# A change to a kernel

A Trainium2 kernel in raw Bass. Each change is traced through the code before it is run; then its result is given, and at the end why.

## The inputs

From the reference program:

~~~python
kernel_name = 'mk_flamingo_gated_d2_seqx_r8_112fb4'
~~~

The reference program's inputs, by name, type and shape:

~~~text
x: float32 [64, 64, 128]
ctx_1024: float32 [64, 64, 128]
g_xattn: float32 [2]
g_ffn: float32 [2]
L0_xattn_wq: float32 [128, 128]
L0_xattn_wk: float32 [128, 128]
L0_xattn_wv: float32 [128, 128]
L0_xattn_wo_w: float32 [128, 128]
L0_xattn_wo_b: float32 [128]
L0_ffn_gate_w: float32 [64, 128]
L0_ffn_gate_bias: float32 [64]
L0_ffn_Wg: float32 [64, 88, 128]
L0_ffn_Wu: float32 [64, 88, 128]
L0_ffn_Wd: float32 [64, 128, 88]
L0_ffn_Sg: float32 [176, 128]
L0_ffn_Su: float32 [176, 128]
L0_ffn_Sd: float32 [128, 176]
L1_xattn_W_q: float32 [128, 128]
L1_xattn_b_q: float32 [128]
L1_xattn_W_k: float32 [128, 128]
L1_xattn_b_k: float32 [128]
L1_xattn_W_v: float32 [128, 128]
L1_xattn_b_v: float32 [128]
L1_xattn_W_o: float32 [128, 128]
L1_xattn_b_o: float32 [128]
L1_ffn_Wg: float32 [128, 8]
L1_ffn_W1: float32 [8, 128, 512]
L1_ffn_b1: float32 [8, 512]
L1_ffn_W2: float32 [8, 512, 128]
L1_ffn_b2: float32 [8, 128]
~~~

## The kernel

This version passes the check below. Parts that the changes do not touch are left out, as marked.

~~~python
import numpy as np
from contextlib import ExitStack
import concourse.bass as bass
from concourse import mybir
ALU = mybir.AluOpType
ACT = mybir.ActivationFunctionType
AX = mybir.AxisListType
F32 = mybir.dt.float32
F32R = mybir.dt.float32r
BF16 = mybir.dt.bfloat16
I32 = mybir.dt.int32
U32 = mybir.dt.uint32
P = 128
BATCH, SEQ, D = 64, 64, 128
TOK = BATCH * SEQ
# ... lines 16 to 19 left out
GTOK = GB * SEQ
# ... lines 21 to 26 stand in the diff
RSCALE = 2.5
WROW = 2 * I0 + P
TILES = TOK // P
TOPK0 = 8
HALVES = 2
HGROUPS = GROUPS // HALVES
HTILES = TILES // HALVES
CAP = TOK // HALVES + P
BLOCKS = TOK // HALVES * TOPK0 // P + E0
# ... lines 36 to 39 left out
NB = 4
SHB = TILES // 2
HRTB = BLOCKS // NB
RTB = HALVES * HRTB
NBT = SHB + RTB
# ... lines 45 to 53 stand in the diff
FIRST_SHIFT = 8
# ... lines 55 to 62 left out
FC = F1 // P
W1C, W2C, W2B, W1ROW = F1 + FC, F1 + FC, 2 * F1 + FC, 2 * F1 + FC + P
# ... lines 65 to 68 left out
RT1 = HALVES * BATCHES1
# ... lines 70 to 75 stand in the diff
def constants():
# ... lines 77 to 122 left out
def build(nc, A, out):
    x_dram = A["x"].rearrange("b s d -> (b s) d").rearrange("(t p) d -> p t d", p=P)
    out_dram = out.rearrange("b s d -> (b s) d").rearrange("(t p) d -> p t d", p=P)
    with ExitStack() as ctx:
        def sb(name, shape, dt=F32):
            return ctx.enter_context(nc.sbuf_tensor(name, shape, dt))
        def sem(name):
            return ctx.enter_context(nc.semaphore(name))
        bank = [ctx.enter_context(nc.psum_tensor(f"bank{i}", [P, 512], F32)) for i in range(8)]
# ... lines 132 to 142 left out
        cst = sb("cst", [P, C_END])
# ... lines 144 to 146 left out
        blk = sb("blk", [P, B_END])
        lei = sb("lei", [P, P], BF16)
        ones = sb("ones", [P, P], BF16)
        base = sb("base", [P, HALVES, E0], BF16)
# ... lines 151 to 156 left out
        wxflat = wx[:].rearrange("p e w -> p (e w)")
        wcopy = sb("wcopy", [P, WRING, W1C])
        xg1 = sb("xg1", [P, XR, NB, P])
        xgT1 = sb("xgT1", [P, 2, NB, P])
        yb1 = sb("yb1", [P, YR, NB, P])
# ... lines 162 to 173 left out
        gscale = sb("gscale", [P, 1])
        nblk = sb("nblk", [P, 4, HALVES])
        wtot = sb("wtot", [P, TILES])
        gates = sb("gates", [P, 4])
# ... lines 178 to 180 left out
        blk1 = sb("blk1", [P, K_END])
        base1 = sb("base1", [P, HALVES, E1], BF16)
# ... lines 183 to 198 left out
        wqk = sb("wqk", [P, 2, 2 * P])
        wv = sb("wv", [P, P])
        wo = sb("wo", [P, P])
        wr = sb("wr", [P, E0])
        brow = sb("brow", [P, 2, P])
        bcol = sb("bcol", [P, 3])
# ... lines 205 to 214 left out
        with nc.sbuf_tensor("arena", [P, 6144], F32) as arena:
# ... lines 216 to 227 left out
            hT1 = arena[:, 0:WRING * F1].rearrange("p (r c n) -> p r c n", r=WRING, c=FC)
# ... lines 229 to 250 left out
        rank = sb("rank", [P, 16])
        masked = sb("masked", [P, 2 * E0])
        top8 = sb("top8", [P, 2, 8])
        rest = sb("rest", [P, 2 * E0])
        wsel = sb("wsel", [P, 2 * E0])
        wsum = sb("wsum", [P, 2])
        s_const, s_ffw, s_out = sem("const_loaded"), sem("mixture_loaded"), sem("out_stored")
        s_wexp, s_pad = sem("experts_loaded"), sem("pads_zeroed")
        s_tail, s_scat = [[sem(f"{n}{h}") for h in range(HALVES)] for n in ("tails_zeroed", "rows_scattered")]
        s_load = [sem(f"rows_loaded{i}") for i in range(XR)]
        s_store = [sem(f"rows_stored{i}") for i in range(YR)]
        s_gath = [sem(f"rows_gathered{i}") for i in range(4)]
        b_xt, b_xtc, b_gu, b_act, b_h = sem("blk_xt"), sem("blk_xt_copied"), sem("blk_gate_up"), sem("blk_act"), sem("blk_hid")
        b_ht, b_htc, b_y, b_yc = sem("blk_ht"), sem("blk_ht_copied"), sem("blk_down"), sem("blk_y_copied")
# ... lines 265 to 271 stand in the diff
        l_y, l_yc, l_comb = sem("late_down"), sem("late_y_copied"), sem("late_combined")
# ... lines 273 to 279 stand in the diff
                "lg", "lg_read", "sig", "route", "chain")
            names += (
                ("tanh", "k_read", "k_added", "q_read"),
# ... lines 283 to 288 left out
        layers = [layer_semaphores(0), layer_semaphores(1)]
        block = ctx.enter_context(nc.Block())
        def has_group(j):
            return [0 <= j - lag < GROUPS for lag in range(LAGS)]
        def registers(eng, table, at, n, top):
            _, values = nc.values_load_multi_w_load_instructions(
# ... lines 295 to 297 left out
        def slots(step, steps):
            for j in range(steps):
# ... lines 300 to 332 stand in the diff
                for half in range(2):
# ... lines 334 to 364 left out
            def load_rows(m):
                if m >= XR:
                    sp.wait_ge(b_xt, SHB + m - XR + 1)
# ... lines 368 to 376 stand in the diff
                for i in range(DUMMIES):
# ... lines 378 to 390 left out
            for m in range(RTB):
                if m == HRTB:
                    sp.wait_ge(s_tail[1], E0 * 16)
                    sp.wait_ge(s_scat[1], HTILES * TOPK0 * 16)
# ... lines 395 to 400 stand in the diff
                zero_late_tails(h)
                sp.wait_ge(l_tab, (3, 6)[h])
                sp.wait_ge(s_tail[h], (E0 + E1) * 16)
                sp.wait_ge(s_scat[h], HTILES * (TOPK0 + TOPK1) * 16)
                for m in range(h * BATCHES1, (h + 1) * BATCHES1):
                    load_late_rows(m)
            for t in range(0, TILES, FTILES):
                sp.wait_ge(l_comb, (t + FTILES) * TOPK1)
# ... lines 409 to 415 stand in the diff
        STORED1 = [[STORED[1][u] + ((h * BATCHES1 - u + YR - 1) // YR) * 16 for u in range(YR)] for h in range(1, HALVES + 1)]
        @block.tensor
        def _(pe):
# ... lines 419 to 433 stand in the diff
                        pe.wait_ge(S["q_done"], M + 1)
                        pe.wait_ge(S["k_masked"], M + 1)
                        if M:
                            pe.wait_ge(S["probs"], M * 4)
# ... lines 438 to 455 left out
                    def turn(u):
# ... lines 457 to 509 left out
                    def back_attn():
                        pe.wait_ge(S["o_done"], B * 2 + 2)
                        if f:
                            pe.wait_ge(S["v_masked"], F + 1)
                        else:
                            pe.wait_ge(S["resid"], B)
                            pe.wait_ge(keyed, K * (1, 2)[L])
                        for t in range(2):
# ... lines 518 to 523 stand in the diff
                            mm = pe.matmul(w1[:, t * P:(t + 1) * P], ones1[:], row, start=False, stop=True, skip_group_check=True)
                        mm.then_inc(S["y"], 1)
                    def back_turn():
                        pe.wait_ge(S["xn2"], R + 1)
                        for t in range(2):
                            mm = pe.transpose(w3[:, t * P:(t + 1) * P], xn2all[:, R * 2 + t, :], ident)
                        mm.then_inc(S["x2t"], 1)
                    def back_logits():
                        pe.wait_ge(S["x2t_copied"], R + 1)
                        for t in range(2):
                            mm = pe.matmul(w3[:, 2 * P + t * EL:2 * P + (t + 1) * EL], ysb[:, t * P:(t + 1) * P], wr[:, 0:EL], start=True, stop=True)
                        mm.then_inc(S["lg"], 1)
                    def rank_rows():
# ... lines 537 to 549 left out
                        pe.matmul(out, ones[:], bases[:, h, :].unsqueeze(1).to_broadcast([P, 2, EL]), start=False, stop=False, skip_group_check=True)
                        mm = pe.matmul(out[:, EL:2 * EL], ones[:], mask[:, K % 4, 0, :], start=False, stop=True, skip_group_check=True)
# ... lines 552 to 557 stand in the diff
                    if r: back_logits()
                    if f: project_v()
                    if v: values(0); turn(1)
# ... lines 561 to 567 left out
                    if v: values(2); turn(3)
                    if m: shift(2)
                    if f: project_q()
# ... lines 571 to 577 stand in the diff
                    return pe.matmul(w[0:E1, 0:1], total1[:, h, :], ones[:, 0:1], start=True, stop=True, skip_group_check=True)
                if part == 1:
                    pe.wait_ge(l_nb, h * 7 + 5)
                    pe.matmul(w[0:E1, 1:2], blk[0:E1, B_LE:B_LE + E1], nblk1[0:E1, 2, h:h + 1], start=True, stop=True, skip_group_check=True)
                    return pe.matmul(w[:, 128:128 + E1], nblkP1[:, h, :], blk[0:E1, B_LT:B_LT + E1], start=True, stop=True, skip_group_check=True)
                pe.wait_ge(l_nb, h * 7 + 7)
                pe.matmul(w[0:1, 192:192 + BLOCKS1], one[0:E1, 0:1], ends1[:, h, :], start=True, stop=True, skip_group_check=True)
                return pe.matmul(w[0:1, 256:256 + BLOCKS1], nblk1[0:E1, 3, h:h + 1], ends1[:, h, :], start=True, stop=True, skip_group_check=True)
# ... lines 586 to 605 left out
            def experts():
                pe.wait_ge(s_wexp, N_EXP)
                ident = cst[:, C_ID:C_ID + P]
                offsets = {}
# ... lines 610 to 665 left out
                for n in range(NBT):
                    turn_hidden(n)
                    if n + 1 < NBT: gate_up(n + 1)
                    if n + 2 < NBT: turn_rows(n + 2)
# ... lines 670 to 686 stand in the diff
                    if i % NB == 0:
                        pe.wait_ge(l_xtc, m + 1)
                        offsets[m] = registers(pe, tabW1, m * NB, NB, (E1 - 1) * W1ROW)
# ... lines 690 to 696 left out
                def down(i):
                    m, b = i // NB, i % NB
                    pe.wait_ge(l_act, i + 1)
# ... lines 700 to 706 stand in the diff
                for i in range(NBLOCKS1):
                    if i == BLOCKS1 - NB:
                        pe.wait_ge(l_tab, 6)
# ... lines 710 to 724 stand in the diff
                S = layers[L]
                def load_context(j):
                    act.dma_start(arena[:, j % 2 * 2 * GTOK:(j % 2 + 1) * 2 * GTOK],
                                  A["ctxT"][:, j * 2 * GTOK:(j + 1) * 2 * GTOK]).then_inc(S["ctx"][j % 2], 16)
                if L:
                    act.wait_ge(b_y, NBT)
                    for u in range(YR):
# ... lines 732 to 742 stand in the diff
# ... lines 743 to 745 left out
                        for t in range(2):
                            a = act.activation(vals[:, t], w1[:].rearrange("p (n t d) -> p t n d", t=2, d=HD)[:, t], ACT.Copy,
# ... lines 748 to 754 stand in the diff
# ... lines 755 to 763 left out
                    def copy_attn():
                        act.wait_ge(S["at"], B + 1)
                        act.activation(aT[:], w1[:, 0:GTOK], ACT.Copy).then_inc(S["at_copied"], 1)
# ... lines 767 to 784 left out
                    def norm2_apply():
                        act.wait_ge(S["neg2"], B + 1)
                        if L and B == 0:
                            act.wait_ge(s_comb, HTILES * TOPK0)
                        for t in range(2):
                            a = act.activation(xn2all[:, B * 2 + t, :],
                                               x[:, B * GTOK + t * P:B * GTOK + (t + 1) * P], ACT.Identity,
                                               bias=nm2[:, t:t + 1], scale=rs2[:, t:t + 1])
                        a.then_inc(S["xn2"], 1)
                    def copy_xn2():
                        if R:
                            act.wait_ge(S["lg"], R)
                        act.wait_ge(S["x2t"], R + 1)
                        act.activation(ysb[:, 0:GTOK], w3[:, 0:GTOK], ACT.Copy).then_inc(S["x2t_copied"], 1)
                    def read_logits():
                        if R:
                            act.wait_ge(S["route"] if L else S["sig"], (R - 1) * 4 + 1)
                        act.wait_ge(S["lg"], R + 1)
                        if L == 0:
                            act.activation(sg[:], w3[:, 2 * P:2 * P + 2 * E0], ACT.Exp, scale=-1.0).then_inc(S["lg_read"], 1)
                        else:
                            act.activation(sg[:, 0:2 * E1], w3[:, 2 * P:2 * P + 2 * E1], ACT.Copy).then_inc(S["lg_read"], 1)
# ... lines 807 to 812 stand in the diff
                    if v: copy_turned(0)
                    if r: copy_xn2()
# ... lines 815 to 827 left out
# ... lines 828 to 834 stand in the diff
# ... lines 835 to 837 left out
                    act.activation(xgT[:, n % 2, :, :].rearrange("p b n -> p (b n)")[:, 0:w], bank[n % 2][:, 0:w], ACT.Copy).then_inc(b_xtc, 1)
# ... lines 839 to 855 left out
                for n in range(NBT):
                    if n + 1 < NBT: gate(n + 1)
                    if n + 2 < NBT: copy_rows(n + 2)
# ... lines 859 to 870 stand in the diff
                        act.wait_ge(l_y, i - WRING + 1)
                    for c in range(FC):
                        a = act.activation(hT1[:, i % WRING, c, :], bank[2 + i % 3][:, c * P:(c + 1) * P], ACT.Gelu_apprx_tanh,
                                           bias=wcopy[:, i % WRING, F1 + c:F1 + c + 1])
                    a.then_inc(l_act, 1)
                def store_rows(m):
                    act.wait_ge(l_yc, m + 1)
                    act.dma_start(ys1[m * NB * P:(m + 1) * NB * P, :].rearrange("(b p) d -> p b d", p=P), yb1[:, m % YR, :, :].bitcast(I32)).then_inc(s_store[m % YR], 16)
                copy_rows(0)
# ... lines 880 to 917 stand in the diff
                def norm_stats(unit, first_tile, tiles):
                    if L:
                        dve.wait_ge(s_comb, (unit + 1) * 2 * TOPK0)
                    else:
                        dve.wait_ge(s_x[unit], 16)
                    for t in range(first_tile, first_tile + tiles):
                        a = dve.bn_stats(st[:, t, :], x[:, t * P:(t + 1) * P])
                    a.then_inc(S["stats"], 1)
                    dve.wait_ge(S["stats"], unit + 1)
                    for t in range(first_tile, first_tile + tiles):
                        a = dve.bn_aggr(mv[:, t, :], st[:, t, :])
# ... lines 929 to 937 stand in the diff
                        dve.scalar_tensor_tensor(nm[:, F * 2:F * 2 + 2], mv[:, F * 2:F * 2 + 2, 0], -1.0, rs[:, F * 2:F * 2 + 2],
                                                 ALU.mult, ALU.mult).then_inc(S["neg"], 1)
# ... lines 940 to 963 left out
                    def bias_queries():
# ... lines 965 to 970 stand in the diff
                        dve.wait_ge(S["resid"], B + 1)
                        for t in range(2):
                            a = dve.bn_stats(st2[:, t, :], x[:, B * GTOK + t * P:B * GTOK + (t + 1) * P])
# ... lines 974 to 978 left out
                    def norm2_neg():
                        dve.wait_ge(S["rstd2"], B * 2 + 2)
                        if B:
                            dve.wait_ge(S["xn2"], B)
                        dve.scalar_tensor_tensor(nm2[:], mv2[:, :, 0], -1.0, rs2[:], ALU.mult, ALU.mult).then_inc(S["neg2"], 1)
# ... lines 984 to 1003 left out
                    def score_logits():
                        lg = sg[:, 0:2 * E1].rearrange("p (t e) -> p t e", e=E1)
                        dve.wait_ge(S["lg_read"], R + 1)
                        dve.tensor_reduce(top8[:, 0, 0:2], lg, AX.X, ALU.max).then_inc(S["sig"], 1)
                        dve.wait_ge(S["sig"], R * 2 + 1)
                        dve.tensor_tensor(choice[:, 0:2 * E1].rearrange("p (t e) -> p t e", e=E1), lg,
                                          top8[:, 0, 0:2].unsqueeze(2).to_broadcast([P, 2, E1]), ALU.subtract).then_inc(S["sig"], 1)
                    def ranks(n):
# ... lines 1012 to 1062 left out
                    def choose(n):
                        one_hot = chosen[:, R * 2:R * 2 + 2, :, :]
                        weights = wk1[:, R * 2:R * 2 + 2, :]
# ... lines 1066 to 1089 left out
                    def count_late_rows():
                        dve.wait_ge(l_mask, R + 1)
                        if R > 2:
                            dve.wait_ge(l_rank, R - 2)
                        half = R % HGROUPS == HGROUPS - 1
                        into = total1[:, R // HGROUPS, :] if half else masks1[:, (R + 1) % 4, 2, :]
                        with nc.allow_low_precision(reason="each sum is a whole number of at most 16"):
                            a = dve.tensor_reduce(into, masks1[:, R % 4, :, :].rearrange("p t e -> p e t"), AX.X, ALU.add)
                        if half and R < GROUPS - 1:
                            a = dve.memset(masks1[:, (R + 1) % 4, 2, :], 0.0)
                        a.then_inc(l_cum, 1)
                    def slot_late_rows(n):
# ... lines 1102 to 1132 left out
                        a.then_inc(s_slot, 1)
# ... lines 1134 to 1139 stand in the diff
                        if m: max_rows(1)
                        if r: score_two()
                        if m: max_rows(2)
                        if r: score_three()
# ... lines 1144 to 1152 stand in the diff
                        if r: ranks(1); ranks(2); ranks(3)
# ... lines 1154 to 1160 left out
                    else:
# ... lines 1162 to 1181 left out
                        for t in range(SOONER, TILES):
                            if combined_at[t] == j: combine(t)
# ... lines 1184 to 1192 stand in the diff
                    n = [nblk1[0:E1, i, h:h + 1] for i in range(4)]
                    dve.tensor_scalar(n[0], w[0:E1, 0:1], P / 2 - 0.5, 1.0 / P, ALU.add, ALU.mult).then_inc(l_nb, 1)
# ... lines 1195 to 1232 left out
            def experts():
# ... lines 1234 to 1250 left out
                def shift_keys(h, part):
                    tiles = slice(h * HTILES, (h + 1) * HTILES)
# ... lines 1253 to 1280 left out
                def scale_weights(h):
                    tiles = slice(h * HTILES, (h + 1) * HTILES)
# ... lines 1283 to 1293 left out
                for n in range(NBT):
# ... lines 1295 to 1307 left out
                    if m == HRTB // 2:
# ... lines 1309 to 1326 stand in the diff
                    if i % BLOCKS1 == 0:
                        dve.wait_ge(l_tab, (3, 6)[i // BLOCKS1])
                    if i == 0:
                        dve.wait_ge(s_ffw, N_MIX)
# ... lines 1331 to 1334 left out
                    dve.tensor_copy(wcopy[:, i % WRING, :], wxflat[:, bass.ds(offsets[m][b], W1C)]).then_inc(l_wc, 1)
                def keep_rows(m):
                    dve.wait_ge(l_y, (m + 1) * NB)
# ... lines 1338 to 1344 stand in the diff
                    done = GROUPS + h * 4
# ... lines 1346 to 1360 left out
                def combine(t):
                    dve.wait_ge(s_gath[t % 4], (TILES // 4 * TOPK0 + (t // 4 + 1) * TOPK1) * 16)
                    xt = x[:, t * P:(t + 1) * P]
                    for k in range(TOPK1):
                        if k:
                            dve.wait_ge(l_comb, t * TOPK1 + k)
                        dve.scalar_tensor_tensor(xt, yg1[:, t % 4 * TOPK1 + k, :], wk1[:, t, k:k + 1], xt, ALU.mult, ALU.add).then_inc(l_comb, 1)
# ... lines 1368 to 1379 stand in the diff
                for t in range(HTILES, TILES):
                    combine(t)
# ... lines 1382 to 1389 stand in the diff
                g, t, k = i // (2 * TOPK0), i // TOPK0, i % TOPK0
                if i % (2 * TOPK0) == 0:
# ... lines 1392 to 1427 left out
            def deviation(S, ready, done, unit, var, plus, inverse):
# ... lines 1429 to 1431 left out
                pool.tensor_tensor(inverse, plus, mhalf[:, 0:plus.shape[1]], ALU.pow).then_inc(S[done], 1)
            def deviation2(S, g):
# ... lines 1434 to 1441 stand in the diff
                for i in range(sent, min(sent + n, groups * 2 * TOPK0)):
# ... lines 1443 to 1454 left out
            for j in range(STEPS):
                if j < GROUPS:
                    tiles = slice(j * 2, j * 2 + 2)
# ... lines 1458 to 1477 left out
    I = {k: np.asarray(v) for k, v in inputs.items()}
# ... lines 1479 to 1515 left out
~~~

## The check

Each version is built for the chip and then run in the instruction-level simulator with its race detector on. The run must end, and the outputs must be finite and agree with the reference within bounds. A version can fail by a data race, a semaphore race, a deadlock, NaN or inf, wrong values, a read of memory that it has not written, or a refusal by the build. The simulator fills memory that was never written with NaN and refuses most reads of bytes that still belong to an earlier tile. The race detector takes semaphore waits and drains, with what follows from them, as order. Queue order serves between TensorE's matmuls and transposes, except in the row-tile case below; on another engine it does not order a compute instruction's write after an earlier compute instruction's read, whatever the distance. It also counts as data races, when nothing orders them, two engines on one PSUM bank and 32-partition quadrant, reads included; two matmuls from different row tiles of one tiling mode into one bank and quadrant; and two Pool instructions in which different Q7 cores both read or both write the same 16 partitions, the cores being counted from each operand's start partition. A wait on an engine's compute instruction covers its earlier compute instructions. Most reads of SBUF or PSUM bytes last written under another tensor's name are refused, padding included.

## Change 1, to the kernel above

~~~diff
--- before.py
+++ after.py
@@ -21,6 +21,7 @@
 GROUPS = TOK // GTOK
 LAGS = 6
 STEPS = GROUPS + LAGS - 1
+FULL = GROUPS + 2
 STRIPS = 4
 VW = HD + 1
 E0, I0, TOPG0 = 64, 88, 4
@@ -45,9 +46,9 @@
 XR = 3
 YR = 2
 SHIFT_AT = HRTB + 4
-COMBINE_AT = HRTB + 10
+COMBINE_AT = HRTB + 8
 SPACING = 4
-SOONER = (HRTB - 10 + SPACING - 1) // SPACING
+SOONER = (RTB - COMBINE_AT) // SPACING
 TABLES_AT = 0
 FIRST_GATHERS = 14 * TOPK0
 LATER = 6
@@ -70,6 +71,8 @@
 NBLOCKS1 = HALVES * BLOCKS1
 WRING = 4
 FTILES = 4
+LATE_Y = (1, 6)
+PARTS = ((0, 2), (2, 8), (8, 16), (16, 24), (24, 32))
 C_ID, C_JM, C_HM, C_COS, C_SIN, C_BAND, C_TRI, C_END = 0, 128, 130, 134, 198, 262, 326, 390
 B_LE, B_LT, B_BASE, B_ROW, B_AT, B_OFF, B_SHIFT, B_END = 0, 128, 192, 320, 512, 896, 1024, 1152
 K_BASE, K_AT, K_OFF, K_SHIFT, K_NUM, K_END = 0, 16, 96, 112, 128, 130
@@ -265,7 +268,7 @@
         s_cnt, s_nb, s_tab = sem("blocks_summed"), sem("blocks_known"), sem("tables")
         s_mask, s_cum, s_rank, s_key, s_slot = sem("masked"), sem("summed"), sem("ranked"), sem("keyed"), sem("slotted")
         s_shift, s_wk, s_norm, s_comb = sem("keys_shifted"), sem("weights_picked"), sem("weights_scaled"), sem("combined")
-        s_x = [sem(f"x_loaded{i}") for i in range(4)]
+        s_x = [sem(f"x_loaded{i}") for i in range(len(PARTS))]
         l_mask, l_cum, l_rank, l_slot = sem("late_masked"), sem("late_summed"), sem("late_ranked"), sem("late_slotted")
         l_sum, l_nb, l_tab, l_place = sem("late_blocks_summed"), sem("late_blocks_known"), sem("late_tables"), sem("late_placed")
         l_xt, l_xtc, l_wc, l_up, l_act = sem("late_xt"), sem("late_xt_copied"), sem("late_w_copied"), sem("late_up"), sem("late_act")
@@ -273,7 +276,7 @@
         s_setup, s_half = sem("identities_made"), sem("half_made")
         def layer_semaphores(L):
             names = (
-                "weights", "prep",
+                "weights", "others", "prep",
                 "stats", "varp", "rstd", "neg", "xn", "xt", "xt_copied", "kp", "k_masked", "qp", "q_done", "vp", "v_masked",
                 "scores", "max_done", "shifted", "probs", "pt", "pt_copied", "op", "rden", "o_done",
                 "at", "at_copied", "y", "resid", "stats2", "varp2", "rstd2", "neg2", "xn2", "x2t", "x2t_copied",
@@ -300,33 +303,30 @@
                 step(j, *has_group(j))
         @block.sync
         def _(sp):
-            sp.dma_start(cst[:], A["cst"]).then_inc(s_const, 16)
-            sp.dma_start(blk[:], A["sel0"]).then_inc(s_const, 16)
-            sp.dma_start(blk1[:], A["sel1"]).then_inc(s_const, 16)
+            def first_weights(L, S):
+                pre = f"L{L}_"
+                for n, s in ((1, "k"), (0, "q")):
+                    src = A[pre + "w" + s]
+                    sp.dma_start(wqk[:, n, 0:src.shape[1]], src).then_inc(S["weights"], 16)
+                sp.dma_start(wv[:], A[pre + "wv"]).then_inc(S["weights"], 16)
             def small(L, S):
                 pre = f"L{L}_"
                 if L == 0:
-                    sp.dma_start(gates[:, 0:2], A["g_xattn"].rearrange("(a n) -> a n", a=1).to_broadcast([P, 2])).then_inc(S["weights"], 16)
-                    sp.dma_start(gates[:, 2:4], A["g_ffn"].rearrange("(a n) -> a n", a=1).to_broadcast([P, 2])).then_inc(S["weights"], 16)
-                for n, s in enumerate(("q", "k")):
-                    src = A[pre + "w" + s]
-                    sp.dma_start(wqk[:, n, 0:src.shape[1]], src).then_inc(S["weights"], 16)
-                sp.dma_start(wv[:], A[pre + "wv"]).then_inc(S["weights"], 16)
-                sp.dma_start(wo[:], A[pre + "wo"]).then_inc(S["weights"], 16)
+                    sp.dma_start(gates[:, 0:2], A["g_xattn"].rearrange("(a n) -> a n", a=1).to_broadcast([P, 2])).then_inc(S["others"], 16)
+                    sp.dma_start(gates[:, 2:4], A["g_ffn"].rearrange("(a n) -> a n", a=1).to_broadcast([P, 2])).then_inc(S["others"], 16)
+                sp.dma_start(wo[:], A[pre + "wo"]).then_inc(S["others"], 16)
                 r = A[pre + "router"]
-                sp.dma_start(wr[:, 0:r.shape[1]], r).then_inc(S["weights"], 16)
-                sp.dma_start(brow[:, 0, :], A[pre + "bo"].rearrange("(a n) -> a n", a=1).to_broadcast([P, P])).then_inc(S["weights"], 16)
+                sp.dma_start(wr[:, 0:r.shape[1]], r).then_inc(S["others"], 16)
+                sp.dma_start(brow[:, 0, :], A[pre + "bo"].rearrange("(a n) -> a n", a=1).to_broadcast([P, P])).then_inc(S["others"], 16)
                 if L == 0:
-                    sp.dma_start(brow[:, 1, 0:E0], A["L0_ffn_gate_bias"].rearrange("(a n) -> a n", a=1).to_broadcast([P, E0])).then_inc(S["weights"], 16)
+                    sp.dma_start(brow[:, 1, 0:E0], A["L0_ffn_gate_bias"].rearrange("(a n) -> a n", a=1).to_broadcast([P, E0])).then_inc(S["others"], 16)
                 else:
-                    sp.dma_start(bcol[:, 2:3], A["L1_bv"].rearrange("(n a) -> n a", a=1)).then_inc(S["weights"], 16)
-                    sp.dma_start(bcol[:, 0:1], A["L1_bq"].rearrange("(n a) -> n a", a=1)).then_inc(S["weights"], 16)
-                    sp.dma_start(bcol[:, 1:2], A["L1_bk"].rearrange("(n a) -> n a", a=1)).then_inc(S["weights"], 16)
-            def load_x(first_part, last_part):
-                tiles = TOK // P // 4
-                for t in range(first_part * tiles, last_part * tiles, tiles):
-                    sp.dma_start(x[:, t * P:(t + tiles) * P].rearrange("p (t d) -> p t d", d=P),
-                                 x_dram[:, t:t + tiles, :]).then_inc(s_x[t // tiles], 16)
+                    sp.dma_start(bcol[:, 2:3], A["L1_bv"].rearrange("(n a) -> n a", a=1)).then_inc(S["others"], 16)
+                    sp.dma_start(bcol[:, 0:1], A["L1_bq"].rearrange("(n a) -> n a", a=1)).then_inc(S["others"], 16)
+                    sp.dma_start(bcol[:, 1:2], A["L1_bk"].rearrange("(n a) -> n a", a=1)).then_inc(S["others"], 16)
+            def load_x(part):
+                t, end = PARTS[part]
+                sp.dma_start(x[:, t * P:end * P].rearrange("p (t d) -> p t d", d=P), x_dram[:, t:end, :]).then_inc(s_x[part], 16)
             mixed = A["mix0"].rearrange("p (c w) -> p c w", w=CW[0])
             def load_piece(e, c, times, q, r, n):
                 experts, chunks = slice(e, e + 16 * (times - 1) + 1, 16), slice(c, c + 11 * (times - 1) + 1, 11)
@@ -368,9 +368,15 @@
                 rows[m] = registers(sp, tabR, m * NB, NB, (ROWS - P) * D)
                 for b in range(NB):
                     sp.dma_start(xg[:, m % XR, b, :].bitcast(I32), flat[bass.ds(rows[m][b], P * D)].rearrange("(p d) -> p d", d=D)).then_inc(s_load[m % XR], 16)
-            load_x(0, 1)
+            load_x(0)
+            sp.dma_start(cst[:], A["cst"]).then_inc(s_const, 16)
+            first_weights(0, layers[0])
+            sp.dma_start(blk[:], A["sel0"]).then_inc(s_const, 16)
+            sp.dma_start(blk1[:], A["sel1"]).then_inc(s_const, 16)
+            load_x(1)
             small(0, layers[0])
-            load_x(1, 4)
+            for part in range(2, len(PARTS)):
+                load_x(part)
             load_experts()
             sp.wait_ge(s_setup, 8)
             for h in range(HALVES):
@@ -395,6 +401,7 @@
                 load_rows(m)
                 if m == HRTB // 2:
                     sp.wait_ge(s_slot, GROUPS * 2)
+                    first_weights(1, layers[1])
                     small(1, layers[1])
             load_mixture()
             for h in range(HALVES):
@@ -409,7 +416,7 @@
                 sp.dma_start(out_dram[:, t:t + FTILES, :],
                              x[:, t * P:(t + FTILES) * P].rearrange("p (t d) -> p t d", d=P)).then_inc(s_out, 16)
             sp.wait_ge(s_out, TILES // FTILES * 16)
-        N_SMALL = [9 * 16, 9 * 16]
+        N_FIRST, N_OTHERS = 3 * 16, 6 * 16
         N_MIX = (2 * E1 + 1 + E1) * 16
         N_EXP = 26 * 3 * 16
         STORED = [[((h * HRTB - u + YR - 1) // YR) * 16 for u in range(YR)] for h in range(1, HALVES + 1)]
@@ -419,15 +426,16 @@
             ident = cst[:, C_ID:C_ID + P]
             def attention(L):
                 S = layers[L]
-                pe.wait_ge(s_setup, 8)
-                pe.wait_ge(S["weights"], N_SMALL[L])
+                pe.wait_ge(s_setup, 6)
+                pe.wait_ge(S["weights"], N_FIRST)
                 if L:
+                    pe.wait_ge(S["others"], N_OTHERS)
                     pe.matmul(w2[0:1, 384:512], bcol[:, 2:3], wo[:], start=True, stop=True).then_inc(S["bias_row"], 1)
                     pe.wait_ge(S["prep"], 1)
                 row = crow[0:1, :] if L else brow[0:1, 0, :]
                 mask, totals, bases = ((masks, total, base), (masks1, total1, base1))[L]
                 masked, summed, ranked, keyed = ((s_mask, s_cum, s_rank, s_key), (l_mask, l_cum, l_rank, l_slot))[L]
-                def step(j, f, m, v, b, r, k):
+                def step(j, f, m, v, b, r, k, piece=""):
                     F, M, V, B, R, K = j, j - 1, j - 2, j - 3, j - 4, j - 5
                     EL = (E0, E1)[L]
                     def scores():
@@ -518,6 +526,8 @@
                             mm = pe.transpose(w1[:, t * P:(t + 1) * P], on[:, B % 2, t, :], ident)
                         mm.then_inc(S["at"], 1)
                     def back_out():
+                        if B == 0:
+                            pe.wait_ge(S["others"], N_OTHERS)
                         pe.wait_ge(S["at_copied"], B + 1)
                         for t in range(2):
                             pe.matmul(w1[:, t * P:(t + 1) * P], aT[:, t * P:(t + 1) * P], wo[:], start=True, stop=False, skip_group_check=True)
@@ -552,6 +562,13 @@
                         if L and HGROUPS <= K < HGROUPS + 3:
                             mm = late_tables(0, K - HGROUPS, w1)
                         mm.then_inc(ranked, 1)
+                    if piece:
+                        if piece == "attn": back_attn()
+                        if piece == "out": back_out()
+                        if piece == "turn": back_turn()
+                        if piece == "logits": back_logits()
+                        if piece == "rank": rank_rows()
+                        return
                     if v: turn(0)
                     if r: back_turn()
                     if m: scores()
@@ -571,7 +588,8 @@
                     if k: rank_rows()
                     if v: values(3)
                     if m: shift(3)
-                slots(step, STEPS)
+                slots(step, FULL if L else STEPS)
+                return step
             def late_tables(h, part, w):
                 if part == 0:
                     pe.wait_ge(l_cum, (h + 1) * HGROUPS)
@@ -670,17 +688,21 @@
                     down(n)
                     if TABLES_AT <= n < TABLES_AT + 4:
                         block_tables(n - TABLES_AT)
-            def late_experts():
+            def late_experts(step):
+                S = layers[1]
                 pe.wait_ge(s_ffw, N_MIX)
                 pe.wait_ge(l_tab, 3)
+                pe.wait_ge(S["probs"], GROUPS * 4)
+                pe.wait_ge(S["pt_copied"], GROUPS * 4)
+                pe.wait_ge(S["o_done"], GROUPS * 2)
                 ident = cst[:, C_ID:C_ID + P]
                 offsets = {}
                 def turn_rows(m):
                     pe.wait_ge(s_load[m % XR], (RTB // XR + m // XR + 1) * NB * 16)
-                    if m > 1:
-                        pe.wait_ge(l_xtc, m - 1)
+                    if m:
+                        pe.wait_ge(l_xtc, m)
                     for b in range(NB):
-                        mm = pe.transpose(bank[m % 2][:, b * P:(b + 1) * P], xg1[:, m % XR, b, :], ident)
+                        mm = pe.transpose(bank[0][:, b * P:(b + 1) * P], xg1[:, m % XR, b, :], ident)
                     mm.then_inc(l_xt, 1)
                 def up(i):
                     m = i // NB
@@ -700,7 +722,7 @@
                     if b == 0 and m > 1:
                         pe.wait_ge(l_yc, m - 1)
                     for c in range(FC):
-                        mm = pe.matmul(bank[5 + m % 2][:, b * P:(b + 1) * P], hT1[:, i % WRING, c, :],
+                        mm = pe.matmul(bank[LATE_Y[m % 2]][:, b * P:(b + 1) * P], hT1[:, i % WRING, c, :],
                                        wxflat[:, bass.ds(offsets[m][b] + (W2C + c * P), P)], start=c == 0, stop=c == FC - 1, skip_group_check=True)
                     mm.then_inc(l_y, 1)
                 turn_rows(0)
@@ -710,15 +732,23 @@
                     up(i)
                     if i % NB == 1 and i // NB + 1 < RT1:
                         turn_rows(i // NB + 1)
-                    if i in (2, 6, 10):
-                        late_tables(1, i // 4, bank[7]).then_inc(l_sum, 1)
                     if i > 1: down(i - 2)
+                    if i == 0: step(FULL, *has_group(FULL), "attn"); step(FULL, *has_group(FULL), "turn")
+                    if i == 1: step(FULL, *has_group(FULL), "out"); step(FULL, *has_group(FULL), "logits")
+                    if i == 4: step(FULL, *has_group(FULL), "rank")
+                    if i == 7: step(FULL + 1, *has_group(FULL + 1), "turn")
+                    if i == 8: step(FULL + 1, *has_group(FULL + 1), "logits")
+                    if i == 9: step(FULL + 1, *has_group(FULL + 1), "rank")
+                    if i == 13: step(FULL + 2, *has_group(FULL + 2), "rank")
+                    if i in (16, 20, 24):
+                        if i == 16:
+                            pe.wait_ge(S["lg_read"], GROUPS)
+                        late_tables(1, i // 4 - 4, bank[7]).then_inc(l_sum, 1)
                 down(NBLOCKS1 - 2)
                 down(NBLOCKS1 - 1)
             attention(0)
             experts()
-            attention(1)
-            late_experts()
+            late_experts(attention(1))
         @block.scalar
         def _(act):
             def attention(L):
@@ -732,11 +762,8 @@
                         act.wait_ge(s_store[u], STORED[1][u])
                 load_context(0)
                 load_context(1)
-                if L == 0:
-                    act.wait_ge(S["weights"], N_SMALL[L])
-                    act.activation(gates[:], gates[:], ACT.Tanh).then_inc(S["tanh"], 1)
                 scale = (HD ** 0.5, HD ** -0.5)[L]
-                def step(j, f, m, v, b, r, k):
+                def step(j, f, m, v, b, r, k, piece=""):
                     F, M, V, B, R, K = j, j - 1, j - 2, j - 3, j - 4, j - 5
                     def mask_values():
                         act.wait_ge(S["vp"], F + 1)
@@ -748,7 +775,7 @@
                                                scale=cst[:, C_JM + t:C_JM + t + 1])
                         a.then_inc(S["v_masked"], 1)
                     def norm_apply():
-                        act.wait_ge(S["neg"], F + 1 if L else F // 4 + 1)
+                        act.wait_ge(S["neg"], F + 1 if L else (F + 3) // 4 + 1)
                         if F > 1:
                             act.wait_ge(S["xt"], F - 1)
                         for t in range(2):
@@ -807,6 +834,16 @@
                     def exp_logits():
                         act.wait_ge(S["sig"], R * 2 + 2)
                         act.activation(sc[:, 0:2 * E1], choice[:, 0:2 * E1], ACT.Exp).then_inc(S["a2v"], 1)
+                    if L == 0 and j == 1:
+                        act.wait_ge(S["others"], N_OTHERS)
+                        act.activation(gates[:], gates[:], ACT.Tanh).then_inc(S["tanh"], 1)
+                    if piece:
+                        if piece == "attn": copy_attn()
+                        if piece == "turn": copy_xn2()
+                        if piece == "logits": read_logits()
+                        if piece == "exp": exp_logits()
+                        if piece == "norm": norm2_apply()
+                        return
                     if f and 0 < j < GROUPS - 1:
                         act.wait_ge(S["kp"], j)
                         load_context(j + 1)
@@ -828,7 +865,8 @@
                     if f and L == 0: mask_keys()
                     if b: norm2_apply()
                     if m: exps(3)
-                slots(step, STEPS)
+                slots(step, FULL if L else STEPS)
+                return step
             def experts():
                 def copy_rows(n):
                     act.wait_ge(b_xt, n + 1)
@@ -859,12 +897,12 @@
                     if n >= SHB: keep_rows(n - SHB)
                     if n > SHB: store_rows(n - SHB - 1)
                 store_rows(RTB - 1)
-            def late_experts():
+            def late_experts(step):
                 def copy_rows(m):
                     act.wait_ge(l_xt, m + 1)
                     if m > 1:
                         act.wait_ge(l_up, (m - 1) * NB)
-                    act.activation(xgT1[:, m % 2, :, :].rearrange("p b n -> p (b n)"), bank[m % 2][:, :], ACT.Copy).then_inc(l_xtc, 1)
+                    act.activation(xgT1[:, m % 2, :, :].rearrange("p b n -> p (b n)"), bank[0][:, :], ACT.Copy).then_inc(l_xtc, 1)
                 def gelus(i):
                     act.wait_ge(l_up, i + 1)
                     if i >= WRING:
@@ -880,38 +918,43 @@
                 for i in range(NBLOCKS1):
                     gelus(i)
                     m = i // NB
+                    if i == 0: step(FULL, *has_group(FULL), "attn"); step(FULL, *has_group(FULL), "turn")
+                    if i == 1: step(FULL, *has_group(FULL), "logits")
+                    if i == 3: step(FULL, *has_group(FULL), "exp")
+                    if i == 5: step(FULL, *has_group(FULL), "norm")
+                    if i == 7: step(FULL + 1, *has_group(FULL + 1), "turn")
+                    if i == 8: step(FULL + 1, *has_group(FULL + 1), "logits")
+                    if i == 9: step(FULL + 1, *has_group(FULL + 1), "exp")
                     if i % NB == 1 and m + 1 < RT1: copy_rows(m + 1)
                     if i % NB == 3 and m: store_rows(m - 1)
                 store_rows(RT1 - 1)
             attention(0)
             experts()
-            attention(1)
-            late_experts()
+            late_experts(attention(1))
         @block.vector
         def _(dve):
-            dve.wait_ge(s_const, 48)
+            dve.wait_ge(s_const, 16)
             dve.tensor_copy(idr[:], cst[:, C_ID:C_ID + P]).then_inc(s_setup, 1)
             dve.tensor_copy(idb[:], cst[:, C_ID:C_ID + P]).then_inc(s_setup, 1)
             dve.tensor_copy(band[:], cst[:, C_BAND:C_BAND + 64]).then_inc(s_setup, 1)
-            dve.tensor_copy(lei[:], blk[:, B_LE:B_LE + P]).then_inc(s_setup, 1)
-            dve.tensor_copy(base[:].rearrange("p h e -> p (h e)"), blk[:, B_BASE:B_ROW]).then_inc(s_setup, 1)
             dve.memset(ones[:], 1.0)
             dve.memset(one[:], 1.0)
             dve.memset(masks[:, 0, 2, :], 0.0).then_inc(s_setup, 1)
             dve.memset(masks1[:, 0, 2, :], 0.0)
-            dve.tensor_copy(base1[:].rearrange("p h e -> p (h e)"), blk1[:, K_BASE:K_AT])
             dve.memset(zero[:], 0.0).then_inc(s_setup, 1)
             dve.memset(ones1[:], 1.0).then_inc(s_setup, 1)
+            def constants_spread():
+                dve.wait_ge(s_const, 48)
+                dve.tensor_copy(lei[:], blk[:, B_LE:B_LE + P]).then_inc(s_setup, 1)
+                dve.tensor_copy(base1[:].rearrange("p h e -> p (h e)"), blk1[:, K_BASE:K_AT])
+                dve.tensor_copy(base[:].rearrange("p h e -> p (h e)"), blk[:, B_BASE:B_ROW]).then_inc(s_setup, 1)
             dve.tensor_copy(vm[:].rearrange("p a b h x -> p (a b h) x")[:, :, HD].rearrange("p (n t) -> p n t", t=2),
                             cst[:, C_JM:C_JM + 2].unsqueeze(1).to_broadcast([P, 3 * GB * HEADS // 2, 2]))
             def attention(L):
                 S = layers[L]
                 E = (E0, E1)[L]
-                if L == 0:
-                    dve.wait_ge(S["tanh"], 1)
-                    dve.tensor_scalar(gscale[:], gates[:, 2:3], RSCALE, None, ALU.mult)
-                else:
-                    dve.wait_ge(S["weights"], N_SMALL[L])
+                if L:
+                    dve.wait_ge(S["others"], N_OTHERS)
                     dve.wait_ge(S["bias_row"], 1)
                     dve.tensor_tensor(crow[:], w2[0:1, 384:512], brow[0:1, 0, :], ALU.add)
                 dve.tensor_scalar(bk4[:], cst[:, C_HM:C_HM + 4], bcol[:, 1:2] if L else 0.0, None, ALU.mult).then_inc(S["prep"], 1)
@@ -929,9 +972,11 @@
                     a.then_inc(S["varp"], 1)
                 def part_neg(part):
                     dve.wait_ge(S["rstd"], part * 2 + 2)
-                    tiles = slice(part * 8, part * 8 + 8)
+                    tiles = slice(*PARTS[part])
                     dve.scalar_tensor_tensor(nm[:, tiles], mv[:, tiles, 0], -1.0, rs[:, tiles], ALU.mult, ALU.mult).then_inc(S["neg"], 1)
-                def step(j, f, m, v, b, r, k):
+                def part_stats(part):
+                    norm_stats(part, PARTS[part][0], PARTS[part][1] - PARTS[part][0])
+                def step(j, f, m, v, b, r, k, piece=""):
                     F, M, V, B, R, K = j, j - 1, j - 2, j - 3, j - 4, j - 5
                     def norm_neg():
                         dve.wait_ge(S["rstd"], F * 2 + 2)
@@ -965,6 +1010,9 @@
                         dve.wait_ge(S["qp"], F + 1)
                         dve.tensor_scalar(qT[:, F % 2, :], w0[:, 0:GTOK], bcol[:, 0:1], None, ALU.add).then_inc(S["q_done"], 1)
                     def residual():
+                        if L == 0 and B == 0:
+                            dve.wait_ge(S["tanh"], 1)
+                            dve.tensor_scalar(gscale[:], gates[:, 2:3], RSCALE, None, ALU.mult)
                         dve.wait_ge(S["y"], B + 1)
                         xt = x[:, B * GTOK:(B + 1) * GTOK]
                         dve.scalar_tensor_tensor(xt, w1[:, 0:GTOK], gates[:, L:L + 1], xt, ALU.mult, ALU.add).then_inc(S["resid"], 1)
@@ -1134,6 +1182,15 @@
                     def slot_rows():
                         dve.wait_ge(s_slot, K * 2 + 1)
                         dve.tensor_scalar(slot[:, K * 2:K * 2 + 2, :], top8p[:, K * 2:K * 2 + 2, :], -1.0, None, ALU.add).then_inc(s_slot, 1)
+                    if piece:
+                        if piece == "resid": residual()
+                        if piece == "neg": norm2_neg()
+                        if piece == "logits": score_logits()
+                        if piece == "choose": ranks(0); ranks(1); ranks(2); ranks(3); choose(0); count_late_rows()
+                        if piece == "weights":
+                            for n in range(1, 6): choose(n)
+                        if piece == "slots": slot_late_rows(0); slot_late_rows(1)
+                        return
                     if L == 0:
                         if m: max_rows(0)
                         if r: score_one()
@@ -1144,9 +1201,9 @@
                         if v: outs(0)
                         if b: residual()
                         if r: score_four(); sum_groups()
-                        if j < 3: norm_stats(j + 1, (j + 1) * 8, 8)
+                        if j < 3: part_stats(j + 2)
                         if f: rotate(0, S["kp"], S["k_read"], S["k_added"], kr[:])
-                        if j < 3: part_neg(j + 1)
+                        if j < 3: part_neg(j + 2)
                         if b: norm2_neg()
                         if r: ranks(0)
                         if m: max_rows(3)
@@ -1184,9 +1241,13 @@
                 reused_at = [((t + 4) * TOPK0 - FIRST_GATHERS) // (2 * LATER) for t in range(TILES)]
                 combined_at = [(t - SOONER) // 2 if t < HTILES else min(reused_at[t], t // 2) - 1 for t in range(TILES)]
                 if L == 0:
-                    norm_stats(0, 0, 8)
+                    part_stats(0)
                     part_neg(0)
-                slots(step, STEPS)
+                    part_stats(1)
+                    constants_spread()
+                    part_neg(1)
+                slots(step, FULL if L else STEPS)
+                return step
             def late_tables(h, part, w):
                 at = h * 7
                 if part == 0:
@@ -1309,18 +1370,21 @@
                         scale_weights(0)
                     if m == HRTB:
                         scale_weights(1)
-                    if m >= COMBINE_AT and (m - COMBINE_AT) % SPACING == 0:
-                        combine((m - COMBINE_AT) // SPACING)
+                    if COMBINE_AT <= m:
+                        combine_part((m - COMBINE_AT) // SPACING, (m - COMBINE_AT) % SPACING)
             def combine(t):
+                for part in range(SPACING):
+                    combine_part(t, part)
+            def combine_part(t, part):
                 dve.wait_ge(s_gath[t % 4], (t // 4 + 1) * TOPK0 * 16)
                 if t % HTILES == 0:
                     dve.wait_ge(s_norm, 4 * (t // HTILES + 1))
                 xt = x[:, t * P:(t + 1) * P]
-                for k in range(TOPK0):
+                for k in range(part * 2, part * 2 + 2):
                     if k:
                         dve.wait_ge(s_comb, t * TOPK0 + k)
                     dve.scalar_tensor_tensor(xt, yg[t // HTILES][:, t // 2 % 2, t % 2, k, :], wk[:, t, k:k + 1], xt, ALU.mult, ALU.add).then_inc(s_comb, 1)
-            def late_experts():
+            def late_experts(step):
                 offsets = {}
                 def copy_weights(i):
                     m, b = i // NB, i % NB
@@ -1338,7 +1402,7 @@
                     if m >= YR:
                         dve.wait_ge(s_store[m % YR], STORED[1][m % YR] + m // YR * 16)
                     for b in range(NB):
-                        a = dve.tensor_tensor(yb1[:, m % YR, b, :], bank[5 + m % 2][:, b * P:(b + 1) * P], wxflat[:, bass.ds(offsets[m][b] + W2B, P)], ALU.add)
+                        a = dve.tensor_tensor(yb1[:, m % YR, b, :], bank[LATE_Y[m % 2]][:, b * P:(b + 1) * P], wxflat[:, bass.ds(offsets[m][b] + W2B, P)], ALU.add)
                     a.then_inc(l_yc, 1)
                 def place_rows(h, part):
                     mine = slice(h * HTILES, (h + 1) * HTILES)
@@ -1368,12 +1432,22 @@
                 for i in range(3):
                     copy_weights(i)
                 for i in range(NBLOCKS1):
-                    if i in (2, 6, 10):
-                        dve.wait_ge(l_sum, i // 4 + 1)
-                        late_tables(1, i // 4, bank[7])
+                    if i in (16, 20, 24):
+                        dve.wait_ge(l_sum, i // 4 - 3)
+                        late_tables(1, i // 4 - 4, bank[7])
                     if i + 3 < NBLOCKS1: copy_weights(i + 3)
-                    if 4 <= i < 8: place_rows(0, i - 4)
-                    if 12 <= i < 16: place_rows(1, i - 12)
+                    if i == 2: step(FULL, *has_group(FULL), "resid"); step(FULL, *has_group(FULL), "logits")
+                    if i == 3: step(FULL, *has_group(FULL), "choose")
+                    if i == 4: step(FULL, *has_group(FULL), "neg")
+                    if i == 5: step(FULL, *has_group(FULL), "slots")
+                    if i == 6: step(FULL, *has_group(FULL), "weights")
+                    if i == 9: step(FULL + 1, *has_group(FULL + 1), "logits")
+                    if i == 10: step(FULL + 1, *has_group(FULL + 1), "slots")
+                    if i == 11: step(FULL + 1, *has_group(FULL + 1), "choose")
+                    if i == 12: step(FULL + 1, *has_group(FULL + 1), "weights")
+                    if i == 14: step(FULL + 2, *has_group(FULL + 2), "slots")
+                    if 26 <= i < 30: place_rows(0, i - 26)
+                    if 30 <= i < 34: place_rows(1, i - 30)
                     if i % NB == NB - 1: keep_rows(i // NB)
                     if i >= BLOCKS1 + 6 and i % 2 == 0 and (i - BLOCKS1 - 6) // 2 < HTILES:
                         combine((i - BLOCKS1 - 6) // 2)
@@ -1382,8 +1456,7 @@
                 dve.wait_ge(l_comb, TILES * TOPK1)
             attention(0)
             experts()
-            attention(1)
-            late_experts()
+            late_experts(attention(1))
         @block.gpsimd
         def _(pool):
             def scatter(i):
@@ -1434,8 +1507,8 @@
                 deviation(S, "varp2", "rstd2", g, mv2[:, :, 1], ve2[:], rs2[:])
             pool.memset(mhalf[:], -0.5).then_inc(s_half, 1)
             pool.wait_ge(s_half, 1)
-            for part in range(4):
-                tiles = slice(part * 8, part * 8 + 8)
+            for part in range(len(PARTS)):
+                tiles = slice(*PARTS[part])
                 deviation(layers[0], "varp", "rstd", part, mv[:, tiles, 1], ve[:, tiles], rs[:, tiles])
             sent = 0
             def scatter_some(n, groups):
~~~

### Trace

1. The diff in order.
   - `FULL = GROUPS + 2`. COMBINE_AT, SOONER, LATE_Y and a five-part PARTS are new or changed.
   - `s_x` grows to five semaphores. A layer semaphore "others" is added.
   - SP: `first_weights` is split from `small`. The first loads now run x part 0, cst, k/q/v weights, sel0, sel1, x part 1, the others, then the other x parts.
   - PE: it waits `s_setup` 6, weights 48, and others 96 in `back_out`. The last layer-1 steps become pieces inside `late_experts`. Turned rows use bank 0 only, down uses banks 1 and 6, and bank 7 tables move to i = 16, 20, 24.
   - ACT: tanh moves to j == 1, the `neg` threshold changes, and pieces are added.
   - DVE: `s_const` wait 16, `constants_spread`, five statistic parts, gscale in `residual`, `combine_part`, pieces, and `place_rows` at 26 to 33.
   - Pool: five deviations.

2. Sizes. TOK = 4096, TILES = 32, and a group covers two tiles, so GROUPS = 16, STEPS = 21 and FULL = 18. BLOCKS = 2048·8/128 + 64 = 192, so HRTB = 48, RTB = 96 and COMBINE_AT = 56. SOONER = 40//4 = 10. The old value was (38 + 3)//4 = 10, the same.

3. Counts of the split weights. `first_weights` issues k, q and wv: 3·16 = 48 = N_FIRST. In layer 0 "others" has two gates, wo, router, bo and the gate bias: 6·16. In layer 1 it has wo, router, bo, bv, bq and bk: 6·16. Each wait asks for the whole total, so every DMA must have landed. This closes on `N_FIRST, N_OTHERS = 3 * 16, 6 * 16`.

4. `s_setup`. Early increments: idr, idb, band, the masks memset, zero, ones1 = 6. `constants_spread` adds lei and base = 8. All are on DVE, so PE's wait for 6 covers the identities. Is lei, base or base1 read too soon? `rank_rows` runs from K = 0 at j = 5 and waits on masks that DVE makes after `constants_spread`; a wait on DVE covers the earlier copies. SP's `wait_ge(s_setup, 8)` is still reachable.

5. `s_const`. The SP lines are `sp.dma_start(cst[:], A["cst"]).then_inc(s_const, 16)`, then three weight DMAs on another semaphore, then `blk` and `blk1`, each also `.then_inc(s_const, 16)`. No SP wait stands between them. DVE now does `dve.wait_ge(s_const, 16)` and reads `cst` in `tensor_copy(idr[:], cst[...])`. Formerly it waited for 48, which only all three can give. Is 16 provably cst's 16?

6. The Trainium skill's DMA page says that a DMA's engines finish independently and post +1 each, that completion is not FIFO per issuing engine, and that two in-flight DMAs sharing a semaphore can fill each other's count. Here three may be in flight: cst 390 columns wide, blk 1152, blk1 130. blk1 is about a third of cst's bytes. A sum such as 10 from cst and 6 from blk1 meets 16. Issue order on SP gives no completion order, and nothing DVE does first waits on cst elsewhere. The wait `s_const >= 16` can therefore be met by different increments, and `cst` may be read before it has landed. The later `dve.wait_ge(s_const, 48)` in `constants_spread` comes after those reads and cannot help them. This suspicion stays open as a fault.

7. Compare the other partial counts printed. `s_x` has one semaphore per part. `s_load[m % XR]` and `s_store[m % YR]` are per slot. `s_tail[h]` waits for `E0 * 16` before `zero_late_tails` issues more. So `s_const` at 16 of 48 is the one printed new wait that stops below increments already in flight.

8. The `neg` threshold. Groups 0, 1-3, 4-7, 8-11 and 12-15 need neg 1, 2, 3, 4, 5. `(F + 3) // 4 + 1` gives F=0: 1, F=1: 2, F=3: 2, F=4: 2, F=5: 3, F=8: 3, F=12: 4. It is one short at F = 4, 8 and 12. Can ACT run ahead? `part_neg(j + 2)` runs in DVE steps 0, 1 and 2. By step 4 ACT's exps of earlier steps have followed DVE's row maxima, whose step 3 comes after `part_neg(4)`. The exact wait lines are left out; the max_done and shifted semaphores and the `max_rows` order support it. Likely covered, not certain from print.

9. Statistics order. DVE does parts 0, 1, then 2, 3, 4. Pool's `for part in range(len(PARTS))` matches. `norm_stats` waits stats `unit + 1`, 1 to 5, and part_neg waits rstd 2, 4, 6, 8, 10. Widths 2, 6, 8, 8, 8 fit where 8 did. No cycle: part 1's statistics need only `s_x[1]`.

10. tanh and gscale. ACT at j == 1 waits for the full others count. `residual` at B == 0 (j = 3) waits tanh and writes gscale before routing at j = 4. `brow[:, 1]` is read by routing, after that tanh wait, so it is ordered as well.

11. `combine_part`. m = 56 gives t 0 part 0, m = 59 part 3, m = 95 t 9 part 3. k runs 2·part and 2·part + 1, eight in all, with `wait_ge(s_comb, t * TOPK0 + k)` keeping the chain. Reuse of a gather slot depends on later `s_comb` counts, so the repeated `s_gath` wait stays good.

12. Late pieces. Step 18 is B=15, R=14, K=13; step 19 is R=15, K=14; step 20 is K=15. PE issues attn, out, two turns, two logits and three ranks, which cover these. ACT has attn, turn, logits, exp, norm, then turn, logits, exp. DVE has resid, logits, choose, neg, slots, weights, then logits, slots, choose, weights, then slots. PE's out at i = 1 needs ACT's attn at i = 0. DVE's resid at i = 2 needs out at i = 1. ACT's norm at i = 5 needs DVE's neg at i = 4. PE's turn at i = 7 follows. No backward edge appears in the printed lines.

13. Banks. Late turns use 0, down 1 and 6, up 2 to 4, and tables 7 after `lg_read` 16. `turn_rows(m)` waits `l_xtc >= m`, which closes reuse of bank 0. Down's bank reuse keeps `l_yc >= m - 1`. The mapping of w1 and w3 is left out; banks 5 and 7 remain for them.

14. Weighing. Pieces, combines and weight counts close. The `neg` count is short but probably ordered through DVE. The `s_const` wait for 16 with three unordered DMAs on one semaphore is met first, at DVE's first instruction, on any schedule the detector examines. It should be reported as a semaphore race, with a data race on `cst` the form it takes otherwise.

Verdict before the run: it fails with a semaphore race (chance of passing: 17 in 100).

### Result

The version failed with a semaphore race.

~~~text
SemaphoreRace: DVE (I-21677) waits for semaphore $100 const_loaded >= 16, which can be met by SP (I-53) (incremented it to 16) and also by SP (I-58) (incremented it to 48): on hardware the wait may pass after either.
~~~

## Trying a fix

Steps 5 and 6 found it: $100 is `s_const`; 16 and 48 are the counts after SP's I-53 (`cst`) and I-58 (`blk1`). Later increments must follow the `cst` load; an SP wait supplies that and keeps the total 48 for any left-out waiter.

~~~diff
--- before.py
+++ after.py
@@ -372,4 +372,5 @@
             sp.dma_start(cst[:], A["cst"]).then_inc(s_const, 16)
             first_weights(0, layers[0])
+            sp.wait_ge(s_const, 16)
             sp.dma_start(blk[:], A["sel0"]).then_inc(s_const, 16)
             sp.dma_start(blk1[:], A["sel1"]).then_inc(s_const, 16)
~~~

Only `cst` can now bring `s_const` to 16; both later increments follow SP's wait, which follows the full load, and DVE's 48 still counts all three. No cycle arises, since the `cst` load needs nothing from another engine. The short `neg` count of step 8 stays covered by DVE's order. The main risk is a second fault, hidden so far, in the late pieces, whose bank and buffer names are partly left out. Chance of passing: 73 in 100.

The patched version passed the check.

The run confirms that 16 on `s_const` now means `cst` alone; it was not made on a chip. The patch cures the fault but adds more order than needed: SP issues `blk`, `blk1`, x part 1 and all that follows only after `cst` has landed, so that overlap is given up. A separate semaphore for `blk` and `blk1` would keep it, if every wait that needs those two loads then waited on that semaphore instead. The forecast's cover for `neg` rests on left-out lines; no try changed that threshold.

## Why change 1 failed

The Trainium skill's DMA page gives the rule that step 6 applies. When a wait counts a DMA's increment, an increment that it did not count is safe only when it is ordered after that wait or after the increments which the wait counted. Before the change, DVE's first wait asked for 48, the full total of the three loads, so no partial count was trusted. A chip could be harmed too: DVE could build `idr`, `idb` and `band` from bytes of `cst` that have not landed (not run).

The trace in hindsight. Steps 5 and 6 decided it and hold. Step 8 is right that the threshold "is one short at F = 4, 8 and 12": `PARTS` is in tiles and a group has two, and F = 4 gives 7 // 4 + 1 = 2 while its part needs 3. The cover for that shortage rested on left-out `max_rows` and exps lines. The patched version leaves the threshold untouched and passes the check, which settles that doubt for the simulator only. Step 13's mapping of w1 and w3 also rested on left-out lines.

To carry over. When a wait on a DMA semaphore stops below its full total, check that every increment which it does not count is ordered after the wait or after the increments which it counts; without that order, a partial count does not name the transfer that landed.
